# A change to a kernel

A Trainium2 kernel in raw Bass. Each change is traced through the code before it is run; then its result is given, and at the end why.

## The inputs

From the reference program:

~~~python
kernel_name = 'mk_adaln_d1_jaxref_r4_e501ff'
_drawn_inputs = setup_inputs
def setup_inputs(seed: int=0):
    np.random.seed(seed)
    _w = jnp.asarray
    def _L0_attn_setup():
        import jax, jax.numpy as jnp
        import numpy as np
        N_HEAD = 16
        key = jax.random.key(seed)
        k1, k2, k3 = jax.random.split(key, 3)
        B, T, C = (4, 512, 512)
        x = jax.random.normal(k1, (B, T, C), dtype=jnp.float32)
        W_attn = jax.random.normal(k2, (3 * C, C), dtype=jnp.float32) * 0.02
        W_proj = jax.random.normal(k3, (C, C), dtype=jnp.float32) * 0.02
        return {'x': x, 'W_attn': W_attn, 'W_proj': W_proj}
    _L0_attn_in = _L0_attn_setup()
    def _L0_ffn_setup():
        import jax, jax.numpy as jnp
        import numpy as np
        B, P = (32, 64)
        DIMS = [512, 1024, 1024, 512]
        key = jax.random.key(seed)
        ks = jax.random.split(key, 7)
        def lin(k, fan_out, fan_in):
            s = 1.0 / np.sqrt(fan_in)
            return jax.random.uniform(k, (fan_out, fan_in), jnp.float32, -s, s)
        return {'classifier_input': jax.random.normal(ks[0], (B, P, DIMS[0]), jnp.float32), 'W1': lin(ks[1], DIMS[1], DIMS[0]), 'b1': jax.random.uniform(ks[2], (DIMS[1],), jnp.float32, -0.02, 0.02), 'W2': lin(ks[3], DIMS[2], DIMS[1]), 'b2': jax.random.uniform(ks[4], (DIMS[2],), jnp.float32, -0.02, 0.02), 'W3': lin(ks[5], DIMS[3], DIMS[2]), 'b3': jax.random.uniform(ks[6], (DIMS[3],), jnp.float32, -0.02, 0.02)}
    _L0_ffn_in = _L0_ffn_setup()
    _L0_c = _w((lambda *s: np.random.randn(*s).astype(np.float32) * 0.05)(8, 512))
    _L0_wmod = _w((lambda *s: np.random.randn(*s).astype(np.float32) * 0.05)(512, 6 * 512) * 512 ** (-0.5))
    _d = {'L0_attn_x': _L0_attn_in['x'], 'L0_attn_W_attn': _L0_attn_in['W_attn'], 'L0_attn_W_proj': _L0_attn_in['W_proj'], 'L0_ffn_W1': _L0_ffn_in['W1'], 'L0_ffn_b1': _L0_ffn_in['b1'], 'L0_ffn_W2': _L0_ffn_in['W2'], 'L0_ffn_b2': _L0_ffn_in['b2'], 'L0_ffn_W3': _L0_ffn_in['W3'], 'L0_ffn_b3': _L0_ffn_in['b3'], 'L0_c': _L0_c, 'L0_wmod': _L0_wmod}
    _x0 = _d['L0_attn_x']
    _d['L0_attn_x'] = jax.random.normal(jax.random.fold_in(jax.random.key(seed), 1), (8, 512, 512), dtype=_x0.dtype)
    del _x0
    return _d
def setup_inputs(seed=0):
    import zlib
    import numpy as np
    out = dict(_drawn_inputs(seed))
    spreads = {}
    factors = {'L0_attn_W_attn': 8.0,
     'L0_attn_W_proj': 8.0,
     'L0_ffn_W1': 10.56,
     'L0_ffn_b1': 64.0,
     'L0_ffn_b2': 64.0,
     'L0_ffn_b3': 63.723,
     'L0_ffn_W2': 2.973}
    for name, (base, spread) in spreads.items():
        noise = np.random.default_rng([zlib.crc32(name.encode()), seed]).standard_normal(out[name].shape)
        drawn = base * np.exp(spread * noise) if base else spread * noise
        out[name] = jnp.asarray(drawn.astype(out[name].dtype))
    for name, factor in factors.items():
        out[name] = (out[name] * factor).astype(out[name].dtype)
    return out
~~~

## The kernel

This version passes the check below. Parts that the changes do not touch are left out, as marked.

~~~python
from contextlib import ExitStack
import concourse.bass as bass
from concourse import mybir
F32 = mybir.dt.float32
F32R = mybir.dt.float32r
F16 = mybir.dt.float16
BF16 = mybir.dt.bfloat16
ALU = mybir.AluOpType
ACT = mybir.ActivationFunctionType
AX = mybir.AxisListType
P = 128
B, T, C = 8, 512, 512
H, D = 16, 32
F = 1024
NC_ = C // P
NF = F // P
NT = T // P
PAIRS = H // 2
GROUPS = H // 4
UNITS = 5
SOFTMAX_SCALE = float(D) ** -0.5
P_SHIFT = 12 * 0.6931471805599453
MASKED = -1e30
EPS = 1e-5
GATE_FLOOR = 0.25
VW = 3 * D + 1
TERMS = ((0, 0), (0, 1), (1, 0))
def f32(ap):
    return ap.bitcast(F32)
def wait_apart(engine, sem, value, held):
    engine.wait_ge(*held)
    engine.wait_ge(sem, value)
class Memory:
    def __init__(self, nc, ctx):
        self.nc, self.ctx = nc, ctx
    def sb(self, name, shape, dt=F32):
        return self.ctx.enter_context(self.nc.sbuf_tensor(name, shape, dt))
    def banks(self, name, n):
        return [self.ctx.enter_context(self.nc.psum_tensor(f"{name}{i}", [P, 512], F32)) for i in range(n)]
    def sem(self, name):
        return self.ctx.enter_context(self.nc.semaphore(name))
def build(nc, x, wqkv_t, wproj_t, w1_t, b1_c, w2_t, b2_c, w3_t, b3, c_t, wmod, attn_dram, gate_dram, out):
    with ExitStack() as ctx:
        mem = Memory(nc, ctx)
# ... lines 45 to 62 left out
def setup(nc, ident, mod_cols, wqkv, mask_qk, mask_kq, ident_bf, wqkv_t, c_t, wmod, gate_dram):
    SIX = 6 * C
    GATES = (2, 5)
    with ExitStack() as ctx:
        mem = Memory(nc, ctx)
# ... lines 68 to 83 left out
        with nc.Block() as block:
            @block.sync
            def _(sp):
                sp.dma_start(cc[:], c_t.rearrange("(c p) b -> p c b", p=P)).then_inc(c_in, 16)
                for c in range(NC_):
                    sp.dma_start(raw[:, c, :], wqkv_t[c * P:(c + 1) * P, :]).then_inc(raw_in[c], 16)
                for c in range(NC_):
                    sp.dma_start(wm[:, c, :], wmod[c * P:(c + 1) * P, :]).then_inc(wm_in[c], 16)
                sp.wait_ge(gate_step, 5)
                sp.dma_start(gate_dram.rearrange("b (g n) -> b g n", g=2), gates[:]).then_inc(gates_out, 16)
                sp.wait_ge(gates_out, 16)
            @block.gpsimd
            def _(pool):
                nc.gpsimd.memset(ident[:], 0.0).then_inc(pool_step, 1)
                nc.gpsimd.memset(ident_bf[:], 0.0).then_inc(pool_step, 1)
                nc.gpsimd.memset(mask_qk[:], 0.0).then_inc(pool_step, 1)
                nc.gpsimd.memset(mask_kq[:], 0.0).then_inc(pool_step, 1)
                pool.wait_ge(pool_step, 4)
                for m in (ident, ident_bf):
                    nc.gpsimd.affine_select(out=m[:], in_=m[:], compare_op=ALU.not_equal, fill=1.0, base=0,
# ... lines 104 to 109 left out
            def _(act):
                act.wait_ge(c_in, 16)
                nc.scalar.activation(silu[:], cc[:], ACT.Exp, scale=-1.0).then_inc(exp_done, 1)
                for c in range(NC_):
                    act.wait_ge(raw_in[c], 16)
                    nc.scalar.copy(wqkv[:, 0, c, :], raw[:, c, :]).then_inc(w_hi, 1)
                for j, plus in ((0, 0.0), (1, 1.0), (3, 0.0), (4, 1.0)):
                    act.wait_ge(mod_mm, j + 1)
                    nc.scalar.activation(rows[:, j * C:(j + 1) * C], psum[j][0:B, :], ACT.Identity, bias=plus)\
                        .then_inc(rows_done, 1)
            @block.vector
            def _(dve):
# ... lines 122 to 125 left out
                dve.wait_ge(silu_step, 2)
                nc.vector.tensor_tensor(silu[:], silu[:], cc[:], ALU.mult).then_inc(silu_step, 1)
                for c in range(NC_):
                    dve.wait_ge(w_hi, c + 1)
# ... lines 130 to 135 left out
                g = rows[:].rearrange("b (s j n) -> b s j n", s=2, j=3)[:, :, 2, :]
                nc.vector.tensor_scalar(sign[:], g, 0.0, 2.0, ALU.is_ge, ALU.mult).then_inc(gate_step, 1)
                nc.vector.scalar_tensor_tensor(out=flip[:], in0=g, scalar=-1.0, in1=g, op0=ALU.mult, op1=ALU.max)\
                    .then_inc(gate_step, 1)
# ... lines 140 to 142 left out
                dve.wait_ge(gate_step, 4)
                nc.vector.tensor_tensor(gates[:], sign[:], flip[:], ALU.mult).then_inc(gate_step, 1)
                dve.wait_ge(col_mm, 1)
                nc.vector.tensor_copy(mod_cols[:].rearrange("p s j b -> p (s j b)"), psum[6][:, 0:4 * NC_ * B])
# ... lines 147 to 165 left out
BY_QUERY = ((0, 0, 3, 0), (1, 0, 2, 0), (1, 0, 0, 384), (2, 1, 3, 0), (3, 1, 2, 0), (3, 1, 0, 384),
            (4, 0, 1, 0), (4, 1, 1, 256))
BY_KEY = ((0, 0, 0, 0), (1, 0, 3, 0), (1, 0, 1, 128), (2, 1, 0, 0), (3, 1, 3, 0), (3, 1, 1, 128),
          (4, 0, 2, 0), (4, 1, 2, 256))
LO_ON_POOL = (0, 1, 3, 4)
LO_ON_DVE = (2,)
def diagonals(bank, u, by_key):
    first = {t: col if by_key else col + P * t for u2, _, t, col in (BY_KEY if by_key else BY_QUERY) if u2 == u}
    if u in (0, 2):
        at = list(first.values())[0]
        return bank[:, at:at + P]
    if u == 4:
        at = 0 if by_key else P
        return bank[:].rearrange("p (h n) -> p h n", h=2)[:, :, at:at + P]
    at = min(first.values())
    return bank[:, at:at + 2 * P].rearrange("p (h n) -> p h n", h=2)
def mask_for(mask, u):
    return mask[:] if u in (0, 2) else mask[:].unsqueeze(1).broadcast_to([P, 2, P])
TURN, QK, V = "turn", "qk", "v"
def qk(f):
    return [(QK, f, c) for c in range(NC_)]
def values(g, t):
    return [(V, g, t, i) for i in range(2)]
NEXT_FROM = 4
SEQUENCE = [(TURN, c) for c in range(NC_)] + qk(0) + qk(1) + qk(2) + qk(3) + values(0, 0) + values(0, 1) \
    + values(0, 2) + qk(4) + values(0, 3) + qk(5) + qk(6) + qk(7) \
    + values(1, 0) + values(1, 1) + values(1, 2) + values(1, 3)
STATS_AT = [(0, 3), (1, 0), (1, 1), (1, 3)]
NORM_AT = [(2, 3), (3, 0), (3, 1), (3, 3)]
PER_SLOT = (6, 6, 6, 6, 6, 7, 7, 8)
SLOT_ORDER = [(NEXT_FROM + i) % PAIRS for i in range(PAIRS)]
WORK = {p: [[] for _ in range(UNITS)] for p in SLOT_ORDER}
# ... lines 198 to 201 left out
def last_item(item):
    return item[0] == TURN or item[-1] == (NC_ - 1 if item[0] == QK else 1)
def unit_of(item):
    return item if item[0] == TURN else item[:-1]
ORDER = [unit_of(i) for i in SEQUENCE if last_item(i)]
LIN = len(ORDER)
assert LIN % 2 == 0
def attention(nc, mem, x, wqkv, ident, mask_qk, mask_kq, ident_bf, mod_cols, attn_dram):
# ... lines 210 to 214 left out
    minus_half = mem.sb("minus_half", [P, NT])
    mod_now = mem.sb("mod_now", [P, 2 * NC_])
    full = mem.sb("full", [P, 2, T])
    h = mem.sb("h_parts", [P, 2, NC_, T], F32R)
    qk_parts = mem.sb("qk_parts", [P, 2, 2, 2, T], F32R)
# ... lines 220 to 222 left out
    max_rows = mem.sb("max_rows", [2 * NT, 2, P], F32R)
    prob = mem.sb("prob", [P, UNITS, 512])
    prob_hi = mem.sb("prob_hi", [P, 2, UNITS, 512], F16)
    prob_lo = mem.sb("prob_lo", [P, 2, UNITS, 512], F16)
    o_sum = mem.sb("o_sum", [P, 2, NT, 2, D])
    o_rcp = mem.sb("o_rcp", [P, 2, NT, 2, 1])
    o = mem.sb("o_rows", [P, 2, NT, P])
    score_bank, key_bank, lin_bank = mem.banks("score", 2), mem.banks("key_score", 2), mem.banks("lin", 2)
    o_bank, turn_bank = mem.banks("o_bank", 1)[0], mem.banks("turn", 1)[0]
    x_in = [mem.sem(f"x_in{t}") for t in range(NT)]
    aggr_done, var_ready, rstd_ready, x_norm, mod_ready = (
        mem.sem(n) for n in ("aggr_done", "var_ready", "rstd_ready", "x_norm", "mod_ready"))
    lin_done, lin_act, lin_taken = (mem.sem(n) for n in ("lin_done", "lin_act", "lin_taken"))
    v_mid_ready, v_split = (mem.sem(n) for n in ("v_mid_ready", "v_split"))
    stack_in = [mem.sem(f"stack_in{g}") for g in range(GROUPS)]
    score_done, score_taken, max_hi, turn_done, turn_taken = (
        mem.sem(n) for n in ("score_done", "score_taken", "max_hi", "turn_done", "turn_taken"))
    max_in = [mem.sem(f"max_in{p}") for p in range(PAIRS)]
    key_done, prob_ready, lo_dve, lo_pool, pv_done, o_taken, o_scaled, consts, ones_ready = (
        mem.sem(n) for n in ("key_done", "prob_ready", "lo_dve", "lo_pool", "pv_done", "o_taken", "o_scaled",
                             "consts", "ones_ready"))
    o_out = [mem.sem(f"o_out{g}") for g in range(2)]
    LIN_CREDITS, SCORE_CREDITS, KEY_CREDITS, PV_CREDITS, SCALED_CREDITS, V_CREDITS = 2, 2, 2, 4, 2, 2
    O_CREDITS = 1
    STACK_DMAS = 3 * 4
    V_UNITS = 2 * NT
    def lin_no(n, unit):
        return LIN * n + ORDER.index(unit)
    def lin_bank_of(unit):
        return lin_bank[ORDER.index(unit) % 2]
    def v_no(n, g, t):
        return V_UNITS * n + NT * g + t
    def v_before(g, t):
        place = ORDER.index((V, g, t))
        return max([NT * o[1] + o[2] + 1 for i, o in enumerate(ORDER[:place]) if o[0] == V and (place - i) % 2 == 0],
                   default=0)
    def unit_no(b, p, u):
        return PAIRS * UNITS * b + UNITS * p + u
    def behind(b, p, lag, first):
        if p < lag:
            return None if first else (b - 1, p - lag + PAIRS)
        return (b, p - lag) if p - lag < PAIRS else None
    def work(b, p, u, more):
        if p >= PAIRS or (p >= NEXT_FROM and not more):
            return ()
        return [(b + 1 if p >= NEXT_FROM else b, item) for item in WORK[p][u]]
    def before_first():
        return [item for p in range(NEXT_FROM, PAIRS) for step in WORK[p] for item in step]
    TAIL = 4
    def over_batches(engine, slot):
        for p in range(PAIRS):
            slot(0, p, True, True)
        with engine.Fori(1, B - 1) as b:
            for p in range(PAIRS):
                slot(b, p, False, True)
        for p in range(PAIRS + TAIL):
            slot(B - 1, p, False, False)
    with nc.Block() as block:
        @block.sync
        def _(sp):
            def load_x(n):
                for t in range(NT):
                    sp.dma_start(xt[:, t, :], x[n, t * P:(t + 1) * P, :]).then_inc(x_in[t], 16)
            def load_stack(n, g):
                sp.wait_ge(lin_taken, LIN_CREDITS + lin_no(n, (QK, 2 * g + 1)) + 1)
                for block_row, (q_part, k_part) in enumerate(((0, 0), (1, 0), (0, 1))):
                    for j in range(4):
                        src = f32(qk_parts[32 * j:32 * j + 32, g % 2, :, :, :]).rearrange("p s l n -> p (s l) n")
                        step = 2 + k_part - q_part
                        sp.dma_start(f32(stack[32 * block_row:32 * block_row + 32, :, 4 * g + j, :]),
                                     src[:, q_part:q_part + step + 1:step, :]).then_inc(stack_in[g], 16)
            def after_item(n, item):
                if item[0] == QK and item[1] % 2 and last_item(item):
                    load_stack(n, item[1] // 2)
# ... lines 297 to 301 left out
            def slot(b, p, first, more):
                if p == 0 and more:
                    wait_apart(sp, lin_done, lin_no(b, (TURN, NC_ - 1)) + 1, (o_out[0], 16))
                    load_x(b + 1)
                for u in range(UNITS):
                    for n, item in work(b, p, u, more):
                        after_item(n, item)
                    done = behind(b, p, 4, first)
                    if u == 1 and done and done[1] % 2:
                        g = done[1] // 2
                        wait_apart(sp, o_scaled, SCALED_CREDITS + PAIRS * done[0] + done[1] + 1, (o_out[0], 16))
                        cols = slice(g * P, (g + 1) * P)
                        sp.dma_start(attn_dram[done[0], :, cols].rearrange("(t p) n -> p t n", p=P),
                                     o[:, g % 2]).then_inc(o_out[g % 2], 16)
            over_batches(sp, slot)
            for g in range(2):
                sp.wait_ge(o_out[g], 16 + 16 * B * GROUPS // 2)
        @block.gpsimd
        def _(pool):
            nc.gpsimd.memset(minus_half[:], -0.5).then_inc(consts, 1)
            pool.wait_ge(consts, 1)
            pool.sem_inc(lo_pool, len(LO_ON_POOL))
            pool.sem_inc(o_scaled, SCALED_CREDITS)
            def inverse_deviation(n):
                pool.wait_ge(var_ready, n + 1)
                nc.gpsimd.tensor_tensor(rstd[:], var_eps[:], minus_half[:], ALU.pow).then_inc(rstd_ready, 1)
            inverse_deviation(0)
            pool.wait_ge(rstd_ready, 1)
            nc.gpsimd.memset(f32(stack[3 * D:3 * D + 2, 1, :, :]), 1.0).then_inc(ones_ready, 1)
            pool.wait_ge(ones_ready, 1)
            nc.gpsimd.memset(v[:, :, :, 3 * D:VW], 1.0).then_inc(ones_ready, 1)
            pool.wait_ge(ones_ready, 2)
            def v_lowest(n, item):
                if item[0] != V or not last_item(item):
                    return
                g, t = item[1:3]
                hs = slice(g * H // 2, (g + 1) * H // 2)
                rest = full[:, ORDER.index((V, g, t)) % 2, 0:C // 2].rearrange("p (h d) -> p h d", d=D)
                pool.wait_ge(v_mid_ready, v_no(n, g, t) + 1)
                nc.gpsimd.tensor_tensor(v[:, t, hs, 0:D], rest, v[:, t, hs, 2 * D:3 * D], ALU.subtract)\
                    .then_inc(v_split, 1)
            for item in before_first():
                v_lowest(0, item)
            def slot(b, p, first, more):
                for u in range(UNITS):
                    key = behind(b, p, 2, first)
                    if key and u in LO_ON_POOL:
                        pool.wait_ge(prob_ready, KEY_CREDITS + unit_no(*key, u) + 1)
                        nc.gpsimd.tensor_tensor(prob_lo[:, key[1] % 2, u, :], prob[:, u, :],
                                                prob_hi[:, key[1] % 2, u, :], ALU.subtract).then_inc(lo_pool, 1)
                    done = behind(b, p, 4, first)
                    if u == 0 and done:
                        n, q = done
                        pool.wait_ge(o_taken, O_CREDITS + H * n + 2 * q + 2)
                        g = q // 2
                        if q % 2 == 0:
                            pool.wait_ge(o_out[g % 2], 16 + 16 * (GROUPS // 2 * n + g // 2))
                        nc.gpsimd.tensor_tensor(
                            o[:, g % 2, :, q % 2 * 2 * D:(q % 2 + 1) * 2 * D].rearrange("p t (h d) -> p t h d", h=2),
                            o_sum[:, q % 2], o_rcp[:, q % 2].to_broadcast([P, NT, 2, D]), ALU.mult)\
                            .then_inc(o_scaled, 1)
                    for n, item in work(b, p, u, more):
                        v_lowest(n, item)
                    if p == 2 and u == 1 and more:
                        inverse_deviation(b + 1)
            over_batches(pool, slot)
        @block.scalar
        def _(act):
            act.sem_inc(prob_ready, KEY_CREDITS)
            act.sem_inc(turn_taken, 1)
            act.sem_inc(max_in[PAIRS - 1], 32)
            def modulate(n, c):
                if c == 0:
                    act.wait_ge(mod_ready, n + 1)
                    act.wait_ge(v_split, V_CREDITS + V_UNITS * n)
                if c >= 2:
                    act.wait_ge(lin_taken, LIN_CREDITS + lin_no(n, (TURN, c - 2)) + 1)
                for made in (full[:, c % 2, :], h[:, 0, c, :]):
                    last = nc.scalar.activation(made, lin_bank_of((TURN, c))[:], ACT.Identity,
                                                scale=mod_now[:, NC_ + c:NC_ + c + 1], bias=mod_now[:, c:c + 1])
                last.then_inc(lin_act, 1)
            def qk_hi(f):
                nc.scalar.copy(qk_parts[:, f // 2 % 2, f % 2, 0, :], lin_bank_of((QK, f))[:]).then_inc(lin_act, 1)
            def v_high_parts(n, g, t):
                def heads(ap):
                    return ap.rearrange("p (h d) -> p h d", d=D)
                hs = slice(g * H // 2, (g + 1) * H // 2)
                nc.scalar.copy(v[:, t, hs, D:2 * D], heads(lin_bank_of((V, g, t))[:, 0:C // 2])).then_inc(lin_act, 1)
                act.wait_ge(lin_taken, LIN_CREDITS + lin_no(n, (V, g, t)) + 1)
                nc.scalar.copy(v[:, t, hs, 2 * D:3 * D], heads(full[:, ORDER.index((V, g, t)) % 2, 0:C // 2]))\
                    .then_inc(v_mid_ready, 1)
            def after_item(n, item, very_first=False):
                if not last_item(item):
                    return
                unit = unit_of(item)
                if item[0] == QK and item[1] % 2 == 0 and not (very_first and item[1] < 4):
                    g = item[1] // 2
                    act.wait_ge(stack_in[(g - 2) % GROUPS], 16 * STACK_DMAS * (n + 1 if g >= 2 else n))
                act.wait_ge(lin_done, lin_no(n, unit) + 1)
                if item[0] == TURN:
                    modulate(n, item[1])
                elif item[0] == QK:
                    qk_hi(item[1])
                else:
                    v_high_parts(n, item[1], item[2])
            for item in before_first():
                after_item(0, item, very_first=True)
            def slot(b, p, first, more):
                for u in range(UNITS):
                    key = behind(b, p, 2, first)
                    if key:
                        n, q = key
                        bank = key_bank[(UNITS * q + u) % 2]
                        act.wait_ge(key_done, unit_no(n, q, u) + 1)
                        if u == 0:
                            act.wait_ge(pv_done, PV_CREDITS + H * n + 2 * (q - 2) + 2)
                        nc.scalar.activation(prob_hi[:, q % 2, u, :], bank[:], ACT.Exp, scale=SOFTMAX_SCALE,
                                             bias=P_SHIFT)
                        if u in LO_ON_DVE:
                            act.wait_ge(lo_dve, len(LO_ON_DVE) * (PAIRS * n + q) + LO_ON_DVE.index(u) + 1)
                        else:
                            act.wait_ge(lo_pool, len(LO_ON_POOL) * (PAIRS * n + q) + LO_ON_POOL.index(u) + 1)
                        nc.scalar.activation(prob[:, u, :], bank[:], ACT.Exp, scale=SOFTMAX_SCALE, bias=P_SHIFT)\
                            .then_inc(prob_ready, 1)
                    turned = behind(b, p, 1, first)
                    if u == 2 and turned:
                        n, q = turned
                        act.wait_ge(turn_taken, 1 + PAIRS * n + q + 1)
                        for part in range(2):
                            act.dma_start(f32(stack[3 * D + part:3 * D + part + 1, 0, 2 * q:2 * q + 2, :]),
                                          f32(max_rows[:, part, :])).then_inc(max_in[q], 16)
                    for n, item in work(b, p, u, more):
                        after_item(n, item)
            over_batches(act, slot)
        @block.vector
        def _(dve):
            dve.sem_inc(lin_taken, LIN_CREDITS)
            dve.sem_inc(v_split, V_CREDITS)
            dve.sem_inc(score_taken, SCORE_CREDITS)
            dve.sem_inc(lo_dve, len(LO_ON_DVE))
            dve.sem_inc(o_taken, O_CREDITS)
            def row_stats(n, tiles):
                for t in tiles:
                    dve.wait_ge(x_in[t], 16 * (n + 1))
                    nc.vector.bn_stats(stats[:, t, :], xt[:, t, :])
                dve.drain()
                for t in tiles:
                    nc.vector.bn_aggr(mean_var[:, t, :], stats[:, t, :]).then_inc(aggr_done, 1)
            def variance(n):
                dve.wait_ge(aggr_done, NT * (n + 1))
                nc.vector.tensor_scalar_add(var_eps[:], mean_var[:, :, 1], EPS).then_inc(var_ready, 1)
                nc.vector.tensor_copy(mod_now[:], mod_cols[:, 0, :, n]).then_inc(mod_ready, 1)
            def normalise(n, tiles):
                dve.wait_ge(rstd_ready, n + 1)
                for t in tiles:
                    nc.vector.tensor_scalar(xt[:, t, :], xt[:, t, :], mean_var[:, t, 0:1], rstd[:, t:t + 1],
                                            ALU.subtract, ALU.mult).then_inc(x_norm, 1)
            def split_h(n, c):
                nc.vector.tensor_tensor(h[:, 1, c, :], full[:, c % 2, :], f32(h[:, 0, c, :]), ALU.subtract)\
                    .then_inc(lin_taken, 1)
            def qk_lo(f):
                nc.vector.tensor_tensor(qk_parts[:, f // 2 % 2, f % 2, 1, :], lin_bank_of((QK, f))[:],
                                        f32(qk_parts[:, f // 2 % 2, f % 2, 0, :]), ALU.subtract).then_inc(lin_taken, 1)
            def heads(ap):
                return ap.rearrange("p (h d) -> p h d", d=D)
            def v_rest(n, g, t):
                hs = slice(g * H // 2, (g + 1) * H // 2)
                before = v_before(g, t)
                if before:
                    dve.wait_ge(v_split, V_CREDITS + V_UNITS * n + before)
                rest = heads(full[:, ORDER.index((V, g, t)) % 2, 0:C // 2])
                nc.vector.tensor_tensor(rest, heads(lin_bank_of((V, g, t))[:, 0:C // 2]), v[:, t, hs, D:2 * D],
                                        ALU.subtract).then_inc(lin_taken, 1)
            def after_item(n, item):
                if not last_item(item):
                    return
                dve.wait_ge(lin_act, lin_no(n, unit_of(item)) + 1)
                if item[0] == TURN:
                    split_h(n, item[1])
                elif item[0] == QK:
                    qk_lo(item[1])
                else:
                    v_rest(n, item[1], item[2])
            row_stats(0, range(NT))
            variance(0)
            normalise(0, range(NT))
            for item in before_first():
                after_item(0, item)
            def gather_output(n, q, hh):
                dve.wait_ge(pv_done, PV_CREDITS + H * n + 2 * q + hh + 1)
                if hh == 0:
                    dve.wait_ge(o_scaled, PAIRS * n + q + 1)
                parts = o_bank[:, 0:NT * VW].rearrange("p (t w) -> p t w", t=NT)
                nc.vector.tensor_reduce(o_sum[:, q % 2, :, hh, :],
                                        parts[:, :, 0:3 * D].rearrange("p t (k d) -> p t d k", k=3),
                                        axis=AX.X, op=ALU.add)
                nc.vector.reciprocal(o_rcp[:, q % 2, :, hh, :], parts[:, :, 3 * D:VW]).then_inc(o_taken, 1)
            def slot(b, p, first, more):
                for u in range(UNITS):
                    turned = behind(b, p, 1, first)
                    if u == 2 and turned:
                        n, q = turned
                        dve.wait_ge(turn_done, PAIRS * n + q + 1)
                        dve.wait_ge(max_in[(q - 1) % PAIRS], 32 * (n + 1 if q else n))
                        nc.vector.tensor_scalar_mul(max_rows[:, 0, :], turn_bank[0:2 * NT, 0:P], -1.0)\
                            .then_inc(max_hi, 1)
                        dve.wait_ge(max_hi, PAIRS * n + q + 1)
                        nc.vector.scalar_tensor_tensor(
                            out=max_rows[:, 1, :], in0=turn_bank[0:2 * NT, 0:P], scalar=-1.0,
                            in1=f32(max_rows[:, 0, :]), op0=ALU.mult, op1=ALU.subtract).then_inc(turn_taken, 1)
                    weighted = behind(b, p, 3, first)
                    if weighted and u in (2, 4):
                        gather_output(*weighted, u // 2 - 1)
                    if p < PAIRS:
                        bank = score_bank[(UNITS * p + u) % 2]
                        dve.wait_ge(score_done, unit_no(b, p, u) + 1)
                        if u == 4:
                            last = nc.vector.reduce_max(row_max[:, p % 2, :, 1],
                                                        bank[:].rearrange("p (h k) -> p h k", h=2), AX.X)
                        else:
                            for _, hh, t, col in (r for r in BY_QUERY if r[0] == u):
                                last = nc.vector.reduce_max(row_max[:, p % 2, hh, t:t + 1],
                                                            bank[:, col:col + P * (t + 1)], AX.X)
                        last.then_inc(score_taken, 1)
                    key = behind(b, p, 2, first)
                    if key and u in LO_ON_DVE:
                        dve.wait_ge(prob_ready, KEY_CREDITS + unit_no(*key, u) + 1)
                        nc.vector.tensor_tensor(prob_lo[:, key[1] % 2, u, :], prob[:, u, :],
                                                prob_hi[:, key[1] % 2, u, :], ALU.subtract).then_inc(lo_dve, 1)
                    for n, item in work(b, p, u, more):
                        after_item(n, item)
                    if more and (p, u) in STATS_AT:
                        row_stats(b + 1, (STATS_AT.index((p, u)),))
                    if more and (p, u) == STATS_AT[-1]:
                        variance(b + 1)
                    if more and (p, u) in NORM_AT:
                        normalise(b + 1, (NORM_AT.index((p, u)),))
            over_batches(dve, slot)
        @block.tensor
        def _(pe):
            def turn(n, c):
                if c == 0:
                    pe.wait_ge(x_norm, NT * (n + 1))
                bank = lin_bank_of((TURN, c))
                for t in range(NT):
                    mm = nc.tensor.transpose(bank[:, t * P:(t + 1) * P], xt[:, t, c * P:(c + 1) * P], ident[:])
                return mm
            def qk_terms(n, f, c):
                if f == 0:
                    pe.wait_ge(lin_taken, LIN_CREDITS + lin_no(n, (TURN, c)) + 1)
                at = (f % 2) * C + (f // 2) * P
                for k, (wl, hl) in enumerate(TERMS):
                    mm = nc.tensor.matmul(lin_bank_of((QK, f))[:], wqkv[:, wl, c, at:at + P], h[:, hl, c, :],
                                          start=(c == 0 and k == 0), stop=(c == NC_ - 1 and k == 2))
                return mm
            def v_terms(g, t, i):
                at = 2 * C + g * C // 2
                for c in (2 * i, 2 * i + 1):
                    for k, (wl, hl) in enumerate(TERMS):
                        mm = nc.tensor.matmul(lin_bank_of((V, g, t))[:, 0:C // 2], h[:, hl, c, t * P:(t + 1) * P],
                                              wqkv[:, wl, c, at:at + C // 2],
                                              start=(c == 0 and k == 0), stop=(c == NC_ - 1 and k == 2))
                return mm
            def do_item(n, item):
                if item[0] == TURN or item[-1] == 0:
                    place = ORDER.index(unit_of(item))
                    if ORDER[place - 2][0] == TURN:
                        pe.wait_ge(lin_act, lin_no(n, unit_of(item)) - 1)
                    else:
                        pe.wait_ge(lin_taken, lin_no(n, unit_of(item)) + 1)
                if item[0] == TURN:
                    mm = turn(n, item[1])
                elif item[0] == QK:
                    mm = qk_terms(n, item[1], item[2])
                else:
                    mm = v_terms(*item[1:])
                if last_item(item):
                    mm.then_inc(lin_done, 1)
            pe.sem_inc(pv_done, PV_CREDITS)
            for item in before_first():
                do_item(0, item)
            pe.wait_ge(ones_ready, 2)
            def masks(b, p, u, key):
                if p < PAIRS:
                    bank = score_bank[(UNITS * p + u) % 2]
                    pe.wait_ge(score_taken, unit_no(b, p, u) + 1)
                    nc.tensor.matmul(diagonals(bank, u, False), ident_bf[:], mask_for(mask_qk, u),
                                     start=True, stop=False, skip_group_check=True)
                if key:
                    bank = key_bank[(UNITS * key[1] + u) % 2]
                    pe.wait_ge(prob_ready, unit_no(*key, u) + 1)
                    nc.tensor.matmul(diagonals(bank, u, True), ident_bf[:], mask_for(mask_kq, u),
                                     start=True, stop=False, skip_group_check=True)
            def scores_by_query(b, p, u):
                bank = score_bank[(UNITS * p + u) % 2]
                if u == 0:
                    pe.wait_ge(stack_in[p // 2], 16 * STACK_DMAS * (b + 1))
                for _, hh, t, col in (r for r in BY_QUERY if r[0] == u):
                    head, n = 2 * p + hh, P * (t + 1)
                    mm = nc.tensor.matmul(bank[:, col:col + n], stack[0:3 * D, 0, head, t * P:(t + 1) * P],
                                          stack[0:3 * D, 1, head, 0:n], start=False, stop=True,
                                          skip_group_check=True)
                mm.then_inc(score_done, 1)
            def scores_by_key(b, p, u):
                bank = key_bank[(UNITS * p + u) % 2]
                if u == 0:
                    pe.wait_ge(max_in[p], (64 if p == PAIRS - 1 else 32) + 32 * b)
                for _, hh, t, col in (r for r in BY_KEY if r[0] == u):
                    head, n = 2 * p + hh, T - P * t
                    mm = nc.tensor.matmul(bank[:, col:col + n], stack[0:3 * D + 2, 1, head, t * P:(t + 1) * P],
                                          stack[0:3 * D + 2, 0, head, t * P:T], start=False, stop=True,
                                          skip_group_check=True)
                mm.then_inc(key_done, 1)
# ... lines 615 to 632 left out
            def slot(b, p, first, more):
                for u in range(UNITS):
                    key = behind(b, p, 2, first)
                    masks(b, p, u, key)
                    if p < PAIRS:
                        scores_by_query(b, p, u)
                    if key:
                        scores_by_key(*key, u)
                    turned = behind(b, p, 1, first)
                    if u == 1 and turned:
                        n, q = turned
                        pe.wait_ge(score_taken, SCORE_CREDITS + unit_no(n, q, UNITS))
                        pe.wait_ge(turn_taken, PAIRS * n + q + 1)
                        nc.tensor.transpose(turn_bank[0:2 * NT, 0:P],
                                            row_max[:, q % 2].rearrange("p h t -> p (h t)"), ident[:])\
                            .then_inc(turn_done, 1)
                    for n, item in work(b, p, u, more):
                        do_item(n, item)
                    weighted = behind(b, p, 3, first)
                    if weighted and u in (1, 3):
                        weighted_values(*weighted, u // 2)
            over_batches(pe, slot)
CH = 256
CT = CH // P
HALVES = T // CH
FB = NC_ + 2 * NF
TB = NC_ + 2 * CT
PROJ_AFTER = 2
NORM_AFTER = 4
def mlp(nc, mem, x, attn_dram, gate_dram, weights, b1_c, b2_c, b3, ident, mod_cols, out):
# ... lines 663 to 668 left out
    mod_now = mem.sb("mlp_mod_now", [P, 2 * NC_])
# ... lines 670 to 673 left out
    RING_WORDS = 2 * NF * CH
# ... lines 675 to 677 left out
    full = mem.sb("mlp_full", [P, 2, CH])
# ... lines 679 to 687 left out
    READY = [sum(src.shape[0] // P for src, _ in weights[:n + 1]) for n in range(len(weights))]
# ... lines 689 to 691 left out
    def strip(i):
        at_col, width = strip_at[i] % RING_WORDS, strips[i][0].shape[1]
        return ring[:, at_col:at_col + width]
# ... lines 695 to 703 left out
    F_CREDITS, FULL_CREDITS, T_CREDITS = 4, 2, 4
    def rows_no(k, c):
        return FB * k + c
    def layer_no(k, layer, f):
        return FB * k + NC_ + NF * (layer - 1) + f
    def turned_no(k, c):
        return TB * k + c if k_is_first(k) else TB * k - CT + c
    def k_is_first(k):
        return isinstance(k, int) and k == 0
    def proj_no(k, t):
        return turned_no(k, NC_) + t
    def last_no(k, t, more):
        return TB * k + NC_ + CT + (NC_ + CT if more else 0) + t
    def over_chunks(engine, body):
        for half in range(HALVES):
            body(half, 0, half, True)
        with engine.Fori(1, B - 1) as b:
            for half in range(HALVES):
                body(HALVES * b + half, b, half, True)
        for half in range(HALVES):
            body(HALVES * (B - 1) + half, B - 1, half, half < HALVES - 1)
    def following(b, half):
        return (b, half + 1) if half < HALVES - 1 else (b + 1, 0)
    def fbank_of(k_even_no):
        return fbank[k_even_no % 4]
    def tiles(dram, b, half):
        return dram[b, half * CH:(half + 1) * CH, :].rearrange("(t p) n -> p t n", p=P)
    with nc.Block() as block:
        @block.sync
        def _(sp):
            def load_gate(tile, b, which, sem):
                sp.dma_start(tile[:], gate_dram[b:b + 1, which * C:(which + 1) * C].to_broadcast([P, C])
                             if isinstance(b, int) else
                             gate_dram[bass.ds(b, 1), which * C:(which + 1) * C].to_broadcast([P, C])).then_inc(sem, 16)
            def load_attn(b, half):
                sp.dma_start(at[:], tiles(attn_dram, b, half)).then_inc(at_in, 16)
            def load_x(b, half):
                sp.dma_start(xt[:, half], tiles(x, b, half)).then_inc(res_in[half], 16)
# ... lines 742 to 774 left out
        @block.gpsimd
        def _(pool):
            nc.gpsimd.memset(minus_half[:], -0.5).then_inc(consts, 1)
            pool.wait_ge(consts, 1)
            def inverse_deviation(k):
                pool.wait_ge(var_ready, k + 1)
                nc.gpsimd.tensor_tensor(rstd[:], var_eps[:], minus_half[:], ALU.pow).then_inc(rstd_ready, 1)
            inverse_deviation(0)
            def chunk(k, b, half, more):
                if more:
                    inverse_deviation(k + 1)
            over_chunks(pool, chunk)
# ... lines 787 to 791 left out
            def turned_hi(k, c, at_no):
                act.wait_ge(t_done, turned_no(k, c) + 1)
                nc.scalar.copy(a[:, 0, c, :], tbank[at_no % 4][:, 0:CH]).then_inc(t_act, 1)
            def modulate(k, b, c):
                act.wait_ge(f_done, rows_no(k, c) + 1)
                act.wait_ge(f_split, rows_no(k, c) + 1)
                if c == 0:
                    act.wait_ge(mod_ready, b + 1)
                nc.scalar.activation(full[:, c % 2, :], fbank[c % 4][:, 0:CH], ACT.Identity,
                                     scale=mod_now[:, NC_ + c:NC_ + c + 1], bias=mod_now[:, c:c + 1])\
                    .then_inc(f_act, 1)
            def hidden(k, layer, f):
                act.wait_ge(f_done, layer_no(k, layer, f) + 1)
                act.wait_ge(f_split, layer_no(k, layer, f) + 1)
                bias = (b1_cols, b2_cols)[layer - 1]
                nc.scalar.activation(full[:, f % 2, :], fbank[f % 4][:, 0:CH], ACT.Relu, bias=bias[:, f:f + 1])\
                    .then_inc(f_act, 1)
            def strips_hi(first, end):
                for i in range(first, end):
                    act.wait_ge(strip_in[i % 8], 16 * (i // 8 + 1))
                    nc.scalar.copy(strips[i][1][:, 0, strips[i][2], :], strip(i)).then_inc(w_hi, 1)
# ... lines 813 to 841 left out
        def _(dve):
            dve.sem_inc(f_split, FULL_CREDITS)
            dve.sem_inc(t_taken, T_CREDITS)
            def turned_lo(k, c, at_no):
                dve.wait_ge(t_act, NC_ * k + c + 1)
                nc.vector.tensor_tensor(a[:, 1, c, :], tbank[at_no % 4][:, 0:CH], f32(a[:, 0, c, :]), ALU.subtract)\
                    .then_inc(t_taken, 1)
            def split(dst, c, number, ring):
                dve.wait_ge(f_act, F_CREDITS + number + 1)
                nc.vector.tensor_copy(dst[:, 0, c, :], full[:, ring, :]).then_inc(f_hi, 1)
                dve.wait_ge(f_hi, number + 1)
                nc.vector.tensor_tensor(dst[:, 1, c, :], full[:, ring, :], f32(dst[:, 0, c, :]), ALU.subtract)\
                    .then_inc(f_split, 1)
            def add_attention(k, b, half, t, at_no):
                dve.wait_ge(t_done, proj_no(k, t) + 1)
                if half == 0 and t == 0:
                    dve.wait_ge(ga_in, 16 * (b + 1))
                nc.vector.tensor_tensor(gated[:], tbank[at_no % 4][:], ga[:], ALU.mult).then_inc(t_taken, 1)
                dve.wait_ge(t_taken, T_CREDITS + proj_no(k, t) + 1)
                dve.wait_ge(res_in[half], 16 * (b + 1))
                nc.vector.tensor_tensor(xt[:, half, t, :], xt[:, half, t, :], gated[:], ALU.add).then_inc(x2_ready, 1)
                dve.wait_ge(x2_ready, CT * k + t + 1)
                nc.vector.bn_stats(stats[:, t, :], xt[:, half, t, :]).then_inc(stats_done, 1)
                dve.drain()
                nc.vector.bn_aggr(mean_var[:, t, :], stats[:, t, :]).then_inc(aggr_done, 1)
            def variance(k):
                dve.wait_ge(aggr_done, CT * (k + 1))
                nc.vector.tensor_scalar_add(var_eps[:], mean_var[:, :, 1], EPS).then_inc(var_ready, 1)
            def normalise(k, b, half):
                dve.wait_ge(rstd_ready, k + 1)
                for t in range(CT):
                    nc.vector.tensor_scalar(at[:, t, :], xt[:, half, t, :], mean_var[:, t, 0:1], rstd[:, t:t + 1],
                                            ALU.subtract, ALU.mult).then_inc(x_norm, 1)
                if half == 0:
                    nc.vector.tensor_copy(mod_now[:], mod_cols[:, 1, :, b]).then_inc(mod_ready, 1)
            def finish(k, b, half, t, more):
                dve.wait_ge(t_done, last_no(k, t, more) + 1)
                if half == 0 and t == 0:
                    dve.wait_ge(gb_in, 16 * (b + 1))
                if t:
                    dve.wait_ge(out_ready, CT * k + t)
                nc.vector.tensor_tensor(gated[:], tbank[last_no(0, t, more) % 4][:], b3_rows[:], ALU.add).then_inc(t_taken, 1)
                dve.wait_ge(t_taken, T_CREDITS + last_no(k, t, more) + 1)
                nc.vector.tensor_tensor(gated[:], gated[:], gb[:], ALU.mult).then_inc(out_step, 1)
                dve.wait_ge(out_step, CT * k + t + 1)
                nc.vector.tensor_tensor(xt[:, half, t, :], xt[:, half, t, :], gated[:], ALU.add).then_inc(out_ready, 1)
            def strips_lo(first, end):
                for i in range(first, end):
                    _, dst, c = strips[i]
                    dve.wait_ge(w_hi, i + 1)
                    nc.vector.tensor_tensor(dst[:, 1, c, :], strip(i), f32(dst[:, 0, c, :]), ALU.subtract)\
                        .then_inc(w_split, 1)
# ... lines 894 to 931 left out
        def _(pe):
            def turn_attention(k, c, at_no):
                if c == 0:
                    pe.wait_ge(at_in, 16 * (k + 1))
                pe.wait_ge(t_taken, turned_no(k, c) + 1)
                for t in range(CT):
                    mm = nc.tensor.transpose(tbank[at_no % 4][:, t * P:(t + 1) * P], at[:, t, c * P:(c + 1) * P],
                                             ident[:])
                mm.then_inc(t_done, 1)
            def turn_rows(k, c):
                if c == 0:
                    pe.wait_ge(x_norm, CT * (k + 1))
                pe.wait_ge(f_act, rows_no(k, c) + 1)
                for t in range(CT):
                    mm = nc.tensor.transpose(fbank[c % 4][:, t * P:(t + 1) * P], at[:, t, c * P:(c + 1) * P], ident[:])
                mm.then_inc(f_done, 1)
            def token_rows(weights, data, chunks, t, bank, number, ready):
                pe.wait_ge(t_taken, number + 1)
                for c in range(chunks):
                    if t == 0:
                        ready(c)
                    for i, (wl, dl) in enumerate(TERMS):
                        mm = nc.tensor.matmul(bank[:], data[:, dl, c, t * P:(t + 1) * P], weights[:, wl, c, :],
                                              start=(c == 0 and i == 0), stop=(c == chunks - 1 and i == 2))
                mm.then_inc(t_done, 1)
            def project(k, t, at_no):
                token_rows(wproj, a, NC_, t, tbank[at_no % 4], proj_no(k, t),
                           lambda c: pe.wait_ge(t_taken, T_CREDITS + turned_no(k, c) + 1))
            def last_layer(k, t, more):
                token_rows(w3, y2, NF, t, tbank[last_no(0, t, more) % 4], last_no(k, t, more),
                           lambda c: pe.wait_ge(f_split, FULL_CREDITS + layer_no(k, 2, c) + 1))
            def hidden(k, layer, f):
                weights, data, chunks = ((w1, a, NC_), (w2, y1, NF))[layer - 1]
                pe.wait_ge(f_act, layer_no(k, layer, f) + 1)
                for c in range(chunks):
                    if f == 0:
                        pe.wait_ge(f_split, FULL_CREDITS + 1 + (rows_no(k, c) if layer == 1 else layer_no(k, 1, c)))
                    for i, (wl, dl) in enumerate(TERMS):
                        mm = nc.tensor.matmul(fbank[f % 4][:, 0:CH], weights[:, wl, c, f * P:(f + 1) * P],
                                              data[:, dl, c, :], start=(c == 0 and i == 0),
                                              stop=(c == chunks - 1 and i == 2))
                mm.then_inc(f_done, 1)
# ... lines 974 to 1002 left out
def kernel(L0_attn_x, L0_attn_W_attn, L0_attn_W_proj, L0_ffn_W1, L0_ffn_b1, L0_ffn_W2, L0_ffn_b2, L0_ffn_W3,
# ... lines 1004 to 1016 left out
    ins = {k: nc.dram_tensor(k, a.shape, mybir.dt.from_np(a.dtype), kind="ExternalInput").ap()
           for k, a in arrays.items()}
    attn_dram = nc.dram_tensor("attn_dram", (B, T, C), F32, kind="Internal").ap()
    gate_dram = nc.dram_tensor("gate_dram", (B, 2 * C), F32, kind="Internal").ap()
    out = nc.dram_tensor("out", (B, T, C), F32, kind="ExternalOutput").ap()
# ... lines 1022 to 1025 left out
~~~

## The check

Each version is built for the chip and then run in the instruction-level simulator with its race detector on. The run must end, and the outputs must be finite and agree with the reference within bounds. A version can fail by a data race, a semaphore race, a deadlock, NaN or inf, wrong values, a read of memory that it has not written, or a refusal by the build. The simulator fills memory that was never written with NaN and refuses most reads of bytes that still belong to an earlier tile.

## Change 1, to the kernel above

~~~diff
--- before.py
+++ after.py
@@ -232,7 +232,7 @@
     x_in = [mem.sem(f"x_in{t}") for t in range(NT)]
     aggr_done, var_ready, rstd_ready, x_norm, mod_ready = (
         mem.sem(n) for n in ("aggr_done", "var_ready", "rstd_ready", "x_norm", "mod_ready"))
-    lin_done, lin_act, lin_taken = (mem.sem(n) for n in ("lin_done", "lin_act", "lin_taken"))
+    lin_done, lin_act, lin_taken, h_low = (mem.sem(n) for n in ("lin_done", "lin_act", "lin_taken", "h_low"))
     v_mid_ready, v_split = (mem.sem(n) for n in ("v_mid_ready", "v_split"))
     stack_in = [mem.sem(f"stack_in{g}") for g in range(GROUPS)]
     score_done, score_taken, max_hi, turn_done, turn_taken = (
@@ -331,7 +331,12 @@
             pool.wait_ge(ones_ready, 1)
             nc.gpsimd.memset(v[:, :, :, 3 * D:VW], 1.0).then_inc(ones_ready, 1)
             pool.wait_ge(ones_ready, 2)
-            def v_lowest(n, item):
+            def low_part(n, item):
+                if item[0] == TURN:
+                    c = item[1]
+                    pool.wait_ge(lin_taken, LIN_CREDITS + lin_no(n, item) + 1)
+                    nc.gpsimd.tensor_tensor(h[:, 1, c, :], full[:, c % 2, :], f32(h[:, 0, c, :]), ALU.subtract)\
+                        .then_inc(h_low, 1)
                 if item[0] != V or not last_item(item):
                     return
                 g, t = item[1:3]
@@ -341,7 +346,7 @@
                 nc.gpsimd.tensor_tensor(v[:, t, hs, 0:D], rest, v[:, t, hs, 2 * D:3 * D], ALU.subtract)\
                     .then_inc(v_split, 1)
             for item in before_first():
-                v_lowest(0, item)
+                low_part(0, item)
             def slot(b, p, first, more):
                 for u in range(UNITS):
                     key = behind(b, p, 2, first)
@@ -361,7 +366,7 @@
                             o_sum[:, q % 2], o_rcp[:, q % 2].to_broadcast([P, NT, 2, D]), ALU.mult)\
                             .then_inc(o_scaled, 1)
                     for n, item in work(b, p, u, more):
-                        v_lowest(n, item)
+                        low_part(n, item)
                     if p == 2 and u == 1 and more:
                         inverse_deviation(b + 1)
             over_batches(pool, slot)
@@ -375,11 +380,10 @@
                     act.wait_ge(mod_ready, n + 1)
                     act.wait_ge(v_split, V_CREDITS + V_UNITS * n)
                 if c >= 2:
-                    act.wait_ge(lin_taken, LIN_CREDITS + lin_no(n, (TURN, c - 2)) + 1)
-                for made in (full[:, c % 2, :], h[:, 0, c, :]):
-                    last = nc.scalar.activation(made, lin_bank_of((TURN, c))[:], ACT.Identity,
-                                                scale=mod_now[:, NC_ + c:NC_ + c + 1], bias=mod_now[:, c:c + 1])
-                last.then_inc(lin_act, 1)
+                    act.wait_ge(h_low, NC_ * n + c - 1)
+                nc.scalar.activation(full[:, c % 2, :], lin_bank_of((TURN, c))[:], ACT.Identity,
+                                     scale=mod_now[:, NC_ + c:NC_ + c + 1], bias=mod_now[:, c:c + 1])\
+                    .then_inc(lin_act, 1)
             def qk_hi(f):
                 nc.scalar.copy(qk_parts[:, f // 2 % 2, f % 2, 0, :], lin_bank_of((QK, f))[:]).then_inc(lin_act, 1)
             def v_high_parts(n, g, t):
@@ -456,9 +460,9 @@
                 for t in tiles:
                     nc.vector.tensor_scalar(xt[:, t, :], xt[:, t, :], mean_var[:, t, 0:1], rstd[:, t:t + 1],
                                             ALU.subtract, ALU.mult).then_inc(x_norm, 1)
-            def split_h(n, c):
-                nc.vector.tensor_tensor(h[:, 1, c, :], full[:, c % 2, :], f32(h[:, 0, c, :]), ALU.subtract)\
-                    .then_inc(lin_taken, 1)
+            def h_high(n, c):
+                nc.vector.tensor_scalar(h[:, 0, c, :], lin_bank_of((TURN, c))[:], mod_now[:, NC_ + c:NC_ + c + 1],
+                                        mod_now[:, c:c + 1], ALU.mult, ALU.add).then_inc(lin_taken, 1)
             def qk_lo(f):
                 nc.vector.tensor_tensor(qk_parts[:, f // 2 % 2, f % 2, 1, :], lin_bank_of((QK, f))[:],
                                         f32(qk_parts[:, f // 2 % 2, f % 2, 0, :]), ALU.subtract).then_inc(lin_taken, 1)
@@ -475,10 +479,12 @@
             def after_item(n, item):
                 if not last_item(item):
                     return
+                if item[0] == TURN:
+                    dve.wait_ge(lin_act, lin_no(n, item) + 1)
+                    h_high(n, item[1])
+                    return
                 dve.wait_ge(lin_act, lin_no(n, unit_of(item)) + 1)
-                if item[0] == TURN:
-                    split_h(n, item[1])
-                elif item[0] == QK:
+                if item[0] == QK:
                     qk_lo(item[1])
                 else:
                     v_rest(n, item[1], item[2])
@@ -548,7 +554,7 @@
                 return mm
             def qk_terms(n, f, c):
                 if f == 0:
-                    pe.wait_ge(lin_taken, LIN_CREDITS + lin_no(n, (TURN, c)) + 1)
+                    pe.wait_ge(h_low, NC_ * n + c + 1)
                 at = (f % 2) * C + (f // 2) * P
                 for k, (wl, hl) in enumerate(TERMS):
                     mm = nc.tensor.matmul(lin_bank_of((QK, f))[:], wqkv[:, wl, c, at:at + P], h[:, hl, c, :],
@@ -565,10 +571,7 @@
             def do_item(n, item):
                 if item[0] == TURN or item[-1] == 0:
                     place = ORDER.index(unit_of(item))
-                    if ORDER[place - 2][0] == TURN:
-                        pe.wait_ge(lin_act, lin_no(n, unit_of(item)) - 1)
-                    else:
-                        pe.wait_ge(lin_taken, lin_no(n, unit_of(item)) + 1)
+                    pe.wait_ge(lin_taken, lin_no(n, unit_of(item)) + 1)
                 if item[0] == TURN:
                     mm = turn(n, item[1])
                 elif item[0] == QK:
~~~

### Trace

1. Hunks in order.
- Attention semaphores: `h_low` is added.
- Pool: `v_lowest` becomes `low_part`. For a TURN item it waits on `lin_taken`, reads `full[:, c % 2]` and `h[:, 0, c]`, writes `h[:, 1, c]`, and increments `h_low`. Both call sites are renamed.
- Scalar `modulate`: the wait for c >= 2 becomes `h_low`. One activation into `full` remains, and the one into `h[:, 0, c]` is gone.
- Vector: `split_h` becomes `h_high`, which reads the lin bank and `mod_now`, writes `h[:, 0, c]`, and increments `lin_taken`. `after_item` branches for TURN.
- Tensor: `qk_terms` waits on `h_low`, and `do_item` always waits on `lin_taken`.

2. Operand legality. `h_high` is a VectorE `tensor_scalar` with one PSUM tensor input, two fp32 `[P, 1]` pointer scalars from `mod_now`, and an SBUF output `h[:, 0, c, :]` of F32R, 512 wide. The scalars share a dtype, and only one tensor input is in PSUM. VectorE already writes F32R in `max_rows[:, 0, :]` through `tensor_scalar_mul`. The Pool subtract takes `full` (F32) and `f32(h...)` (F32), all in SBUF, with F32R out. GpSimd has no PSUM access, and none is asked of it here. The Trainium skill does not say that a GpSimd F32R output is refused. Some uncertainty stays here, since every other printed F32R output of a compute instruction is on ScalarE or VectorE, or goes through an `f32` view.

3. Values. Scalar gives `full = scale*x + bias`. Vector gives the same expression in `ALU.mult, ALU.add`, with `mod_now[:, NC_ + c]` as scale and `mod_now[:, c]` as bias, so the operand order matches. Could a different fp32 rounding between the engines break the split? The low part is `full - h[:, 0]`, so the difference of an ulp is carried in the low part. High plus low still gives `full`, up to the rounding of the low part. Values hold.

4. Same-engine read of `mod_now` on Vector. `variance(n)` writes it with `tensor_copy(...).then_inc(mod_ready, 1)`, and program order alone would not make the later scalar read safe. `h_high(n, 0)` runs after `dve.wait_ge(lin_act, lin_no(n, item) + 1)`. That increment comes from Scalar after `act.wait_ge(mod_ready, n + 1)`. The chain copy, `mod_ready`, activation, `lin_act`, `h_high` orders the read. In the other direction, `variance(b + 1)` at (1, 3) overwrites `mod_now` long after all four TURN units of batch b. Vector waited for their `lin_act`, so Scalar's reads are over, and Vector's own reads are over too: Tensor waits for their `lin_taken` increments before later units, and Vector waits for the `lin_act` of those units before the write.

5. PSUM bank of TURN. ORDER places 0 to 3 are turns, using banks 0, 1, 0, 1. For place 2 of batch 0, Tensor waits `lin_taken >= 3`, which is 2 credits plus `h_high` of place 0. That `h_high` itself waited `lin_act >= 1`, so both readers of bank 0 are finished. Place 4 is `(QK, 0)`: `lin_taken >= 5`, credits plus three, so place 2 is released. Place 0 of batch n waits `LIN*n + 1`, which covers place LIN-2 of the previous batch. Scalar and Vector read the same bank one after the other, because Vector waits for `lin_act` of that very unit; no bank conflict arises.

6. `full` between turns. Scalar at c = 2, n = 0 waits `h_low >= 1`, so the Pool read of slot 0 for c = 0 is complete. At c = 3 it waits for 2. For n = 7, c = 3 it waits 30 = 4*7 + 2, which is the increment of c = 1. At c = 0 and 1, the wait `v_split >= V_CREDITS + V_UNITS * n` says that Pool has read all V residues of the earlier batch. Scalar's own reads in `v_high_parts` precede in its queue and are upstream of `v_split`.

7. `full` from turns to values. Formerly Vector read `full` in `split_h` and later overwrote it in `v_rest`, on one engine. Now Pool is the reader. Can `v_rest(n, 0, 0)` overwrite slot 0 or 1 while Pool still reads turn 2 or 3? `v_before` gives 0 there, so no direct wait exists. Vector does wait `lin_act` for that V unit. Scalar waited `lin_done` for it. Tensor issued it after all of `qk(0)`, whose c = 3 item waited `h_low >= 4n + 4`. All four Pool reads are therefore complete, since Tensor runs its matmuls in order. The same chain covers the first V unit of the other parity.

8. `h` itself.
- Pool reads `h[:, 0, c]` after `lin_taken >= 2 + lin_no + 1`, exactly the increment of `h_high(n, c)`. `full` is complete too, because `h_high` came after `lin_act`.
- Tensor's first use waits `h_low >= 4n + c + 1`, incremented by the Pool write, which lies downstream of `h_high`; both parts are ready. Later QK units and V units follow `qk(0)` on Tensor.
- Overwrite for batch n+1: Vector's write follows `lin_done` of the new turn, hence after the V matmuls of batch n in Tensor order. Pool's write comes later still. Pool's old read of `h[:, 0, c]` fed `h_low`, on which those matmuls depended.

9. Counts. `lin_act` still rises once per unit and `lin_taken` once per unit. `h_low` rises only from Pool, four per batch, 32 at the end, with no credits. TURN items have the form `(TURN, c)`, so `lin_no(n, item)` finds them in ORDER. After the TURN branch in `low_part`, `item[0] != V` returns. No wait can be met by a different engine's increment.

10. Deadlock through Pool's new place. In each (p, u) Pool does possibly `prob_lo`, then possibly the scaling, then work. Does work in one unit depend on anything later?
- The `prob_lo` step needs Scalar's exponential of the same unit, issued before Scalar's work.
- The scaling at u = 0 needs `o_taken` from Vector's gather one slot earlier, and an `o_out` from an earlier slot.
- `h_low` for c needs the turn, the activation and `h_high` of the same item, each in the work part of the same unit.
- Scalar's c = 2 needs Pool's c = 0, an earlier item even if both share one unit. Tensor's `qk(0)` needs turns that stand earlier in SEQUENCE.

Tensor's turn 2 now needs `h_high` of turn 0. Of the signals that Vector waits for ahead of work, `score_done` and `prob_ready` are both issued by their engines ahead of work. No backward edge appears.

11. Prologue and last trip. Before the slots, Pool does `inverse_deviation(0)` and three memsets, none depending on turns, then `low_part(0, ...)`. Vector's `variance(0)` and `normalise(0)` precede its items, and Tensor waits `x_norm >= 4`. In the Fori, n is `b + 1` for p >= 4, giving `4n + c - 1` as an expression like the others. In the last batch `more` is false, so no turns for batch 8 occur on any engine. The spread in `WORK` is partly left out, but all engines iterate the same lists.

12. Race between Pool cores: consecutive Pool instructions can skew across cores, but the subtract works partition by partition, and its inputs come behind a semaphore. Every TURN subtract has its own wait.

13. Weighing. No fault followed from the printed lines. The riskiest access is Pool's read of `full` against Vector's later `v_rest` write, closed by `pe.wait_ge(h_low, NC_ * n + c + 1)` ahead of every V unit. The remaining doubt is the F32R output on GpSimd. The forecast is a pass.

Verdict before the run: it passes the check (chance of passing: 88 in 100).

### Result

The version passed the check. It also gave the right result on a Trainium2 chip.

## Why change 1 passed

A near version failed with a data race:

~~~text
PsumBankConflict: PSUM bank conflict (core 0): Activation READ(lin0) and the earlier DVE READ(lin0) both use PSUM bank 4, partitions 0-31, and nothing orders them: the earlier instruction is DVE instruction #30 and engine Activation is only synchronized with DVE instructions through #29.
[cut]
~~~

From that version to this one:

~~~diff
--- before.py
+++ after.py
@@ -335,5 +335,4 @@
                 if item[0] == TURN:
                     c = item[1]
-                    pool.wait_ge(lin_act, lin_no(n, item) + 1)
                     pool.wait_ge(lin_taken, LIN_CREDITS + lin_no(n, item) + 1)
                     nc.gpsimd.tensor_tensor(h[:, 1, c, :], full[:, c % 2, :], f32(h[:, 0, c, :]), ALU.subtract)\
@@ -482,5 +481,5 @@
                     return
                 if item[0] == TURN:
-                    dve.wait_ge(lin_done, lin_no(n, item) + 1)
+                    dve.wait_ge(lin_act, lin_no(n, item) + 1)
                     h_high(n, item[1])
                     return
@@ -573,6 +572,4 @@
                 if item[0] == TURN or item[-1] == 0:
                     place = ORDER.index(unit_of(item))
-                    if ORDER[place - 2][0] == TURN:
-                        pe.wait_ge(lin_act, lin_no(n, unit_of(item)) - 1)
                     pe.wait_ge(lin_taken, lin_no(n, unit_of(item)) + 1)
                 if item[0] == TURN:
~~~

The easiest place to break is the lin bank of a turn. Before the change only Scalar read it. Now `modulate` reads `lin_bank_of((TURN, c))[:]` on Scalar, and `h_high` reads the same bank on Vector. Two engines may not read one PSUM bank and quadrant at once. The Trainium skill counts read against read between ScalarE and VectorE as a collision, and the near run's message shows the checker applies the same rule.

The near version made Vector wait for `lin_done`. That orders it behind the matrix engine's transposes but leaves it free beside Scalar's activation. Its run stopped on `Activation READ(lin0)` against `DVE READ(lin0)`, with Activation synchronized only through #29 while the read was #30. The message names the bank but not the turn; the pair is likely `h_high` and `modulate`.

This version has `dve.wait_ge(lin_act, lin_no(n, item) + 1)`, an increment attached to Scalar's activation on that same unit, so Vector reads second. The order carries on: `h_high` increments `lin_taken`, so the matrix engine's wait on `lin_taken` before refilling the bank covers both readers. Pool's wait on `lin_taken` likewise covers both `full` and `h[:, 0, c, :]`. `h_low` then guards `full` for c >= 2 and the first QK matmuls.

The trace in hindsight. The forecast was right. Step 5 decided it: Scalar and Vector read the bank "one after the other, because Vector waits for `lin_act` of that very unit", which is the order the near version lacked. The recounts hold: `lin_taken` 3 for place 2 and 5 for place 4, 30 for batch 7 at c = 3, and 32 `h_low` increments in all. Step 13 ranked Pool's read of `full` as the riskiest access; the near run shows that the shared bank was at least as exposed. The result settles the doubt of steps 2 and 13 over an F32R output on GpSimd: it was accepted, with right values on the chip too. Step 10's order within a unit rests partly on the left-out filling of `WORK`; the run met no deadlock.

To carry over. When a change gives a PSUM bank a second reader on another engine, check that the later reader waits for the earlier reader's completion and not only for the producer's, and that the wait before the bank is refilled covers both readers.
